# A change to a kernel

A Trainium2 kernel in raw Bass. Each change is traced through the code before it is run; then its result is given, and at the end why.

## The inputs

From the reference program:

~~~python
kernel_name = 'mk_perceiver_d1_seqx_r4_5c07e9'
~~~

The reference program's inputs, by name, type and shape:

~~~text
x: float32 [16, 64, 256]
ctx_1024: float32 [16, 256, 256]
L0_xattn_Wq: float32 [256, 256]
L0_xattn_Wk: float32 [256, 256]
L0_xattn_Wv: float32 [256, 256]
L0_attn_Wq: float32 [256, 256]
L0_attn_Wk: float32 [256, 256]
L0_attn_Wv: float32 [256, 256]
L0_attn_g_scale: float32 []
L0_ffn_gate_w: float32 [8, 256]
L0_ffn_lb_bias: float32 [8]
L0_ffn_expert_gate_w: float32 [8, 128, 256]
L0_ffn_expert_up_w: float32 [8, 128, 256]
L0_ffn_expert_down_w: float32 [8, 256, 128]
L0_ffn_shared_gate_w: float32 [256, 256]
L0_ffn_shared_up_w: float32 [256, 256]
L0_ffn_shared_down_w: float32 [256, 256]
~~~

## The kernel

This version passes the check below. Parts that the changes do not touch are left out, as marked.

~~~python
from contextlib import ExitStack
import concourse.bass as bass
from concourse import mybir
ALU = mybir.AluOpType
ACT = mybir.ActivationFunctionType
AX = mybir.AxisListType
F32 = mybir.dt.float32
F32R = mybir.dt.float32r
F16 = mybir.dt.float16
P = 128
D = 256
KC = D // P
BATCH = 16
SEQ = 64
CTX = 256
TOK = BATCH * SEQ
TILES = TOK // P
GB = P // SEQ
GK = GB * CTX
XH = 4
XD = D // XH
XP = XH // 2
SH = 16
SD = D // SH
SP_ = SH // 2
NE = 8
# ... lines 27 to 32 left out
HALF = TOK // 2
# ... lines 34 to 38 left out
LIFT = 8.317766166719343
# ... lines 40 to 50 left out
def build(nc, x, ctx_t, w_cross, w_self, g_scale, gate_w, lb_bias, w_ffn, ident32, ident16, rank, out):
    with ExitStack() as ctx:
        def sb(name, shape, dt=F32):
            return ctx.enter_context(nc.sbuf_tensor(name, shape, dt))
        def sem(name):
            return ctx.enter_context(nc.semaphore(name))
        id32 = sb("id32", [P, P])
        id16 = sb("id16", [P, P], F16)
        rank_sb = sb("rank_sb", [P, TILES, NE])
        ones = sb("ones", [P, P])
        minus_half = sb("minus_half", [P, 2 * SH])
        g_sb = sb("g_sb", [P, 1])
        g_shift = sb("g_shift", [P, 1])
        half_log = sb("half_log", [P, 1])
        bias_sb = sb("bias_sb", [NE, 1])
        bias_neg = sb("bias_neg", [NE, 1])
        gate_raw = sb("gate_raw", [P, KC, NE])
        gate_hl = [sb(f"gate_{n}", [P, KC, P], F32R) for n in ("hi", "lo")]
        xs = sb("xs", [P, TILES, D])
        wx_raw = sb("wx_raw", [P, 3, KC, D])
        wx = [sb(f"wx_{n}", [P, 3, KC, D], F32R) for n in ("hi", "lo")]
        ws_raw = sb("ws_raw", [P, KC, 3 * D])
        ws = [sb(f"ws_{n}", [P, KC, 3 * D], F32R) for n in ("hi", "lo")]
        stats = [sb(f"stats{n}", [P, TILES, 6]) for n in range(3)]
        meanvar = [sb(f"meanvar{n}", [P, TILES, 2]) for n in range(3)]
        veps = [sb(f"veps{n}", [P, TILES]) for n in range(3)]
        rstd = [sb(f"rstd{n}", [P, TILES]) for n in range(3)]
        xn1 = sb("xn1", [P, 2, D])
        xn2 = sb("xn2", [P, D])
        xn3 = sb("xn3", [P, D])
        lnt = [sb(f"lnt_{n}", [P, KC, TOK], F32R) for n in ("hi", "lo")]
        ln2t = [sb(f"ln2t_{n}", [P, KC, P], F32R) for n in ("hi", "lo")]
        ctx_raw = [sb(f"ctx_raw{n}", [P, KC, GK]) for n in range(2)]
        cx = [sb(f"cx_{n}", [P, 2, KC, GK], F32R) for n in ("hi", "lo")]
        qbd = [sb(f"qbd_{n}", [P, XP, BATCH, P], F32R) for n in ("hi", "lo")]
        kt = [sb(f"kt_{n}", [P, XP, GK], F32R) for n in ("hi", "lo")]
        vx = [sb(f"vx_{n}", [P, 2, GK // P, XH, XD + 1], F16) for n in ("hi", "lo")]
        negmax = sb("negmax", [P, TILES, GB, XP])
# ... lines 89 to 91 left out
        rsum = sb("rsum", [P, TILES, XH])
        att = sb("att", [P, D])
# ... lines 94 to 122 left out
        rcnt = sb("rcnt", [P, NE])
        wmean = sb("wmean", [P, NE])
        coef = sb("coef", [P, TILES, NE])
        wf_raw = [wx_raw[:, :, :, :].rearrange("p a c n -> p (a c n)")[:, n * WC:(n + 1) * WC] for n in range(2)]
        wf_own = [sb(f"wf_{n}", [P, 2, WC], F32R) for n in ("hi", "lo")]
        wf = [[wf_own[n][:, 0, :], wf_own[n][:, 1, :]]
              + [cx[n][:, u].rearrange("p c k -> p (c k)")[:, 0:WC] for u in range(2)] for n in range(2)]
        sg = p32[:, :, :, :].rearrange("p b m k -> p b (m k)")
        h32 = [sq[:, :], raw[:, :]]
        hh = [qbd[n][:, :, :, :].rearrange("p m b q -> p (m b q)").rearrange("p (u t) -> p u t", u=WBUF)
              for n in range(2)]
# ... lines 134 to 140 stand in the diff
        d_ctx = [sem(f"d_ctx{n}") for n in range(2)]
        d_wf = [sem(f"d_wf{n}") for n in range(2)]
        d_out = sem("d_out")
        zeroed = sem("zeroed")
        pool_veps = sem("pool_veps")
        rstd_ready = [sem(f"rstd{n}_ready") for n in range(3)]
        wx_hi, wx_lo = sem("wx_hi"), sem("wx_lo")
        ws_hi, ws_lo = sem("ws_hi"), sem("ws_lo")
        cx_hi, cx_lo = sem("cx_hi"), sem("cx_lo")
# ... lines 150 to 152 left out
        ln1_turned = sem("ln1_turned")
        q_done = sem("q_done")
        s_done, ss_done = sem("s_done"), sem("ss_done")
        k_done, v_done = sem("k_done"), sem("v_done")
        ln2_turned, ln3_turned = sem("ln2_turned"), sem("ln3_turned")
        p_turned, pv_done, spv_done = sem("p_turned"), sem("pv_done"), sem("spv_done")
# ... lines 159 to 170 left out
        const_ready = sem("const_ready")
        stat_ready = sem("stat_ready")
        ln_stats = [sem(f"ln{n}_stats") for n in range(3)]
        xn1_ready, xn2_ready, xn3_ready = sem("xn1_ready"), sem("xn2_ready"), sem("xn3_ready")
        ln1_lo, q_lo = sem("ln1_lo"), sem("q_lo")
        negmax_ready = sem("negmax_ready")
        unit_ready, stack_hi, stack_ready = sem("unit_ready"), sem("stack_hi"), sem("stack_ready")
        ln2_lo, ln3_lo = sem("ln2_lo"), sem("ln3_lo")
        k_lo, v_lo, sv_lo = sem("k_lo"), sem("v_lo"), sem("sv_lo")
        ss_sum, ss_ready = sem("ss_sum"), sem("ss_ready")
        rsum_ready, att_ready, x_cross = sem("rsum_ready"), sem("att_ready"), sem("x_cross")
        rsum2_ready, att2_ready, x_self = sem("rsum2_ready"), sem("att2_ready"), sem("x_self")
# ... lines 183 to 187 left out
        def tile_of(slot, lag):
            g = slot - lag
            return g if 0 <= g < TILES else None
# ... lines 191 to 205 stand in the diff
                if c == 0:
                    sp.wait_ge(wx_lo, 3)
                if c >= 2:
                    sp.wait_ge(wf_lo, c - 1)
                sp.dma_start(wf_raw[c % 2], w_ffn[c]).then_inc(d_wf[c % 2], 16)
            for g in range(1, TILES):
                if g == 2:
                    sp.dma_start(ws_raw[:, :, :], w_self).then_inc(d_ws, 16)
                if g in (4, 5):
                    load_chunk(g - 4)
                if g >= 2:
                    sp.wait_ge(cx_lo, g - 1)
                sp.dma_start(ctx_raw[g % 2][:, :, :], ctx_t[g]).then_inc(d_ctx[g % 2], 16)
            for c in range(2, CHUNKS):
                load_chunk(c)
            for n in range(TILES // 2):
                sp.wait_ge(x_ffn, downs_through(CHUNKS - 2) + 2 * n + 2)
                sp.dma_start(out.rearrange("(t p) d -> p t d", p=P)[:, 2 * n:2 * n + 2, :],
                             xs[:, 2 * n:2 * n + 2, :]).then_inc(d_out, 16)
            sp.wait_ge(d_out, 16 * (TILES // 2))
        @block.gpsimd
        def _(pool):
            def split_hi(dst, src):
                return pool.tensor_scalar(dst, src, 1.0, 0.0, ALU.mult, ALU.add)
            def inverse_std(n, g0, g1, stats_done):
                pool.wait_ge(ln_stats[n], stats_done)
                pool.tensor_scalar(veps[n][:, g0:g1], meanvar[n][:, g0:g1, 1], 1.0, EPS_LN, ALU.mult, ALU.add
                                   ).then_inc(pool_veps, 1)
                count["veps"] += 1
                pool.wait_ge(pool_veps, count["veps"])
                pool.tensor_tensor(rstd[n][:, g0:g1], veps[n][:, g0:g1], minus_half[:, 0:g1 - g0], ALU.pow
                                   ).then_inc(rstd_ready[n], g1 - g0)
            count = {"veps": 0}
            def context_hi(g):
                pool.wait_ge(d_ctx[g % 2], 16 * (g // 2 + 1))
                if g >= 2:
                    pool.wait_ge(v_done, (GK // P) * (g - 1))
                split_hi(cx[0][:, g % 2], ctx_raw[g % 2][:, :, :]).then_inc(cx_hi, 1)
            def context_lo(g):
                pool.wait_ge(cx_hi, g + 1)
                pool.tensor_tensor(cx[1][:, g % 2], ctx_raw[g % 2][:, :, :], cx[0][:, g % 2].bitcast(F32),
                                   ALU.subtract).then_inc(cx_lo, 1)
            def chunk_hi(c):
                pool.wait_ge(d_wf[c % 2], 16 * (c // 2 + 1))
                if c in (2, 3):
# ... lines 251 to 254 left out
            def early_chunk(c):
                chunk_hi(c)
                pool.wait_ge(wf_hi, c + 1)
                pool.tensor_tensor(wf[1][c % WBUF], wf_raw[c % 2], wf[0][c % WBUF].bitcast(F32), ALU.subtract
                                   ).then_inc(wf_lo, 1)
            def early_hidden_lo(k):
                c, half = STEPS[k]
                tokens = slice(half * HALF, (half + 1) * HALF)
                pool.wait_ge(s_done, GB * TILES)
# ... lines 264 to 288 stand in the diff
                g = tile_of(i, 1)
                if g is not None:
                    for b in range(GB):
# ... lines 292 to 294 left out
                        pool.tensor_tensor(ph[1][:, b], p32[:, b], ph[0][:, b], ALU.subtract).then_inc(p_lo, 1)
                g = tile_of(i, 4)
                if g is not None:
                    for b in range(GB):
# ... lines 299 to 301 left out
                        pool.tensor_tensor(sh[1][:, b], s32[:, b], sh[0][:, b], ALU.subtract).then_inc(s_lo, 1)
# ... lines 303 to 311 left out
                if g is not None:
# ... lines 313 to 316 left out
                    pool.tensor_tensor(newton[:, :], guess[:, :], guess[:, :], ALU.mult).then_inc(newton_step, 1)
                    pool.wait_ge(newton_step, 3 * g + 1)
                    pool.tensor_tensor(newton[:, :], newton[:, :], ssm[:, :], ALU.mult).then_inc(newton_step, 1)
# ... lines 320 to 338 left out
        def _(act):
            def keys_hi(g):
                for m in range(XP):
                    act.wait_ge(k_done, XP * g + m + 1)
                    act.copy(kt[0][:, m, :], bank(m)).then_inc(k_hi, 1)
            def values_hi(g):
                for n in range(2):
                    act.wait_ge(v_done, (GK // P) * g + 2 * n + 2)
                    act.copy(vx[0][:, g % 2, 2 * n:2 * n + 2, :, 0:XD],
                             bank(3 - n).rearrange("p (t h d) -> p t h d", t=2, h=XH)).then_inc(v_hi, 1)
# ... lines 349 to 355 left out
            def hidden_hi(k):
# ... lines 357 to 360 left out
                act.copy(hh[0][:, c % WBUF, half * HALF:(half + 1) * HALF], h32[k % 2]).then_inc(h_hi, 1)
            def router_exp(n):
# ... lines 363 to 388 stand in the diff
                    for b in range(GB):
                        act.wait_ge(negmax_ready, GB * g + b + 1)
                        if g >= 1:
                            act.wait_ge(p_lo, GB * (g - 1) + b + 1)
                        for m in range(XP):
                            ins = act.activation(p32[:, b, m], bank(4 + b)[:, m * CTX:(m + 1) * CTX], ACT.Exp,
                                                 bias=negmax[:, g, b, m:m + 1])
                        ins.then_inc(exp_done, 1)
                if 1 <= i < TILES:
                    keys_hi(i)
# ... lines 399 to 402 left out
                if g is not None:
                    for b in range(GB):
# ... lines 405 to 407 left out
                        act.activation(s32[:, b], bank(6 + b).rearrange("p (a q) -> p a q", q=SEQ), ACT.Exp,
                                       bias=g_shift[:, 0:1], scale=g_sb[:, 0:1]).then_inc(sexp_done, 1)
                if i == TILES + 3:
                    router_exp(0)
                    gate_activation(2)
# ... lines 413 to 418 stand in the diff
                if g2 is not None:
                    act.wait_ge(ln2_turned, g2 + 1)
                    act.copy(ln2t[0][:, :, :], bank(6)[:, D:2 * D].rearrange("p (c m) -> p c m", c=KC)
                             ).then_inc(ln2_hi, 1)
                if g3 is not None:
                    act.copy(lnt[0][:, :, g3 * P:(g3 + 1) * P], bank(6)[:, 0:D].rearrange("p (c m) -> p c m", c=KC)
                             ).then_inc(ln3_hi, 1)
                g = tile_of(i, 1)
                if g is not None:
                    for b in range(GB):
# ... lines 429 to 434 stand in the diff
                    act.copy(qt[:, :, :].rearrange("p a q -> p (a q)"), bank(7).bitcast(F16)
                             ).then_inc(qt_ready, 1)
                    act.wait_ge(k_turned, g + 1)
                    src = bank(1).bitcast(F16).rearrange("p (a b k) -> p a b k", a=SP_, b=GB)
                    for j in range(2):
                        rows = slice(j * 4 * SD, (j + 1) * 4 * SD)
                        act.copy(kbd[rows, :, :, j, :], src[rows]).then_inc(kbd_ready, 1)
                g = tile_of(i, 2)
                if g is not None:
# ... lines 444 to 446 left out
                        act.wait_ge(ss_sum, g)
                    act.activation(sq[:, :], bank(0), ACT.Square).then_inc(sq_ready, 1)
# ... lines 449 to 455 stand in the diff
                            act.copy(vbd[0][j * SEQ:(j + 1) * SEQ, g % 3, b, :, j, 0:SD], src[:, :, j]
                                     ).then_inc(sv_hi, 1)
# ... lines 458 to 478 left out
                    for half in range(2):
                        hidden_hi(step_of(c, half))
# ... lines 481 to 489 stand in the diff
                dve.wait_ge(rstd_ready[n], g + 1)
                dve.wait_ge(ln_stats[n], g + 1)
                dve.tensor_scalar(dst, xs[:, g, :], meanvar[n][:, g, 0:1], rstd[n][:, g:g + 1],
                                  ALU.subtract, ALU.mult).then_inc(ready, 1)
            def weights_lo(k, n):
                dve.wait_ge(wx_hi, k + 1)
                dve.tensor_tensor(wx[1][:, n], wx_raw[:, n], wx[0][:, n].bitcast(F32), ALU.subtract
                                  ).then_inc(wx_lo, 1)
            def keys_lo(g):
                for m in range(XP):
                    dve.wait_ge(k_hi, XP * g + m + 1)
                    dve.tensor_tensor(kt[1][:, m, :], bank(m), kt[0][:, m, :].bitcast(F32), ALU.subtract
                                      ).then_inc(k_lo, 1)
            def values_lo(g):
                for n in range(2):
                    dve.wait_ge(v_hi, 2 * g + n + 1)
                    view = (slice(None), g % 2, slice(2 * n, 2 * n + 2), slice(None), slice(0, XD))
                    dve.tensor_tensor(vx[1][view], bank(3 - n).rearrange("p (t h d) -> p t h d", t=2, h=XH),
                                      vx[0][view], ALU.subtract).then_inc(v_lo, 1)
            def context_lo(g):
                dve.wait_ge(cx_hi, g + 1)
                dve.tensor_tensor(cx[1][:, g % 2], ctx_raw[g % 2][:, :, :], cx[0][:, g % 2].bitcast(F32),
                                  ALU.subtract).then_inc(cx_lo, 1)
            def chunk_lo(c):
# ... lines 514 to 516 left out
                dve.tensor_tensor(wf[1][c % WBUF], wf_raw[c % 2], wf[0][c % WBUF].bitcast(F32),
                                  ALU.subtract).then_inc(wf_lo, 1)
            def ln1_part(n):
                dve.wait_ge(ln1_hi, n + 1)
                cols = slice(n * 2 * P, (n + 1) * 2 * P)
                dve.tensor_tensor(lnt[1][:, :, cols].rearrange("p c (t m) -> p t c m", t=2),
                                  bank(4 + n).rearrange("p (t c m) -> p t c m", t=2, c=KC),
                                  lnt[0][:, :, cols].bitcast(F32).rearrange("p c (t m) -> p t c m", t=2),
# ... lines 525 to 559 stand in the diff
                        dve.wait_ge(q_hi, 4 * half + 2 * m + j + 1)
# ... lines 561 to 574 stand in the diff
                if g >= 1:
                    dve.wait_ge(x_done, g)
                dve.tensor_tensor(scaled[:, :].rearrange("p (h d) -> p h d", h=heads), psum[:, :, 0:hd],
                                  rs[:, g, :].unsqueeze(2).to_broadcast([P, heads, hd]), ALU.mult
# ... lines 579 to 585 stand in the diff
                if k == 0:
                    dve.wait_ge(ss_sum, TILES)
                if k == 1:
# ... lines 589 to 592 left out
                dve.tensor_tensor(h32[k % 2], sg[:, k % 2], bank(gate_up_banks(k)[1]), ALU.mult
                                  ).then_inc(h_ready, 1)
            def hidden_lo(k):
# ... lines 596 to 600 left out
                dve.tensor_tensor(hh[1][:, c % WBUF, tokens], h32[k % 2],
                                  hh[0][:, c % WBUF, tokens].bitcast(F32), ALU.subtract).then_inc(h_lo, 1)
            def add_shared(half):
                for t in range(half * TILES // 2, (half + 1) * TILES // 2):
                    dve.wait_ge(down_done, 2 * (t // 2) + 2)
                    y = bank(4 + t % 4 // 2)[:, (t % 2) * D:(t % 2 + 1) * D]
                    dve.tensor_tensor(xs[:, t, :], y, xs[:, t, :], ALU.add).then_inc(x_ffn, 1)
            def add_expert(c):
                for t in range(TILES):
                    dve.wait_ge(down_done, downs_through(c - 1) + 2 * (t // 2) + 2)
                    dve.wait_ge(x_ffn, downs_through(c - 2) + t + 1 if c > SHARED else t + 1)
                    dve.scalar_tensor_tensor(out=xs[:, t, :], in0=bank(4 + t // 2)[:, (t % 2) * D:(t % 2 + 1) * D],
# ... lines 613 to 624 stand in the diff
                    dve.wait_ge(raw_ready, g + 1)
                    if g >= 1:
                        dve.wait_ge(stack_ready, 2 * g)
                    dve.tensor_tensor(unit[:, :, :, :].rearrange("p a h d -> p (a h) d"),
                                      raw[:, :].rearrange("p (h d) -> p h d", d=SD),
                                      rnorm[:, g % 2, :].unsqueeze(2).to_broadcast([P, 2 * SH, SD]), ALU.mult
# ... lines 631 to 639 left out
                if g is not None:
                    if g >= 1:
                        dve.wait_ge(ln2_turned, g)
                    normalize(1, g, xn2[:, :], xn2_ready)
                g = tile_of(i, 5)
                if g is not None:
# ... lines 646 to 653 stand in the diff
                    views = [stack[a][:, :, :, :].rearrange("p h (u w) d -> p h u w d", u=2) for a in range(2)]
                    his = [views[0][:, :, :, 0, :], views[1][:, :, 0, :, :]]
# ... lines 656 to 661 left out
                    for a in range(2):
                        dve.wait_ge(stack_hi, 2 * g + a + 1)
                        dve.tensor_tensor(los[a], twice[a], his[a], ALU.subtract).then_inc(stack_ready, 1)
# ... lines 665 to 668 left out
                if g is not None:
# ... lines 670 to 672 left out
                    dve.tensor_tensor(ln2t[1][:, :, :], bank(6)[:, D:2 * D].rearrange("p (c m) -> p c m", c=KC),
                                      ln2t[0][:, :, :].bitcast(F32), ALU.subtract).then_inc(ln2_lo, 1)
# ... lines 675 to 682 left out
                if g is not None:
                    cols = slice(g * P, (g + 1) * P)
                    dve.wait_ge(ln3_hi, g + 1)
                    dve.tensor_tensor(lnt[1][:, :, cols], bank(6)[:, 0:D].rearrange("p (c m) -> p c m", c=KC),
# ... lines 687 to 692 stand in the diff
                    if g >= 1:
                        dve.wait_ge(ss_ready, g)
                    dve.tensor_reduce(ss[:, :], sq[:, :].rearrange("p (h d) -> p h d", d=SD), AX.X, ALU.add
# ... lines 696 to 701 left out
                if g is not None:
                    dve.wait_ge(sv_hi, 4 * (g + 1))
                    for b in range(GB):
                        for j in range(2):
                            src = bank(6)[b * SEQ:(b + 1) * SEQ, 0:D].rearrange("p (a j d) -> p a j d", j=2, d=SD)
                            view = (slice(j * SEQ, (j + 1) * SEQ), g % 3, b, slice(None), j, slice(0, SD))
                            dve.tensor_tensor(vbd[1][view], src[:, :, j], vbd[0][view], ALU.subtract
# ... lines 709 to 711 left out
                g = tile_of(i, 4)
                if g is not None:
# ... lines 714 to 726 stand in the diff
                ins.then_inc(route, 1)
                count["route"] += 1
                dve.wait_ge(route, count["route"])
            def over_experts(a):
                return a[:, :].unsqueeze(2).to_broadcast([P, TILES, NE])
            def over_tiles(a):
                return a[:, :].unsqueeze(1).to_broadcast([P, TILES, NE])
            def pick_first(src, best, hot):
                step(dve.tensor_reduce(best[:, :], src[:, :, :], AX.X, ALU.max))
                step(dve.tensor_tensor(r1[:, :, :], src[:, :, :], over_experts(best), ALU.is_equal))
                step(dve.tensor_tensor(r1[:, :, :], r1[:, :, :], rank_sb[:, :, :], ALU.mult))
# ... lines 738 to 759 left out
            dve.tensor_tensor(tally[:, :, 0, :], r1[:, :, :], over_experts(rden), ALU.mult).then_inc(tally_ready, 1)
# ... lines 761 to 781 left out
        def _(pe):
            def product(dst, lhs, rhs, k):
                n = 0
                for c in range(k):
                    for a, b in PARTS:
# ... lines 787 to 798 stand in the diff
                        lambda b, c: wx[b][:, 2, c, :], KC).then_inc(v_done, 1)
            def gate_or_up(k, u):
# ... lines 801 to 805 left out
                if k == 1:
                    pe.wait_ge(att_ready, TILES) if u == 0 else pe.wait_ge(raw_ready, TILES)
# ... lines 808 to 820 left out
            def logits(n):
                product(bank(ROUTER_BANKS[n]), lambda a, c: gate_hl[a][:, c, :],
                        lambda b, c: lnt[b][:, c, n * HALF:(n + 1) * HALF], KC).then_inc(logits_done, 1)
            def down_shared(half):
# ... lines 825 to 829 left out
                for t in range(half * TILES // 2, (half + 1) * TILES // 2):
                    product(bank(4 + t % 4 // 2)[:, (t % 2) * D:(t % 2 + 1) * D],
                            lambda a, c: hh[a][:, c, t * P:(t + 1) * P],
                            lambda b, c: wf[b][c][:, 2 * KC * CH:], SHARED).then_inc(down_done, 1)
            def down(c):
                pe.wait_ge(h_lo, step_of(c, 1) + 1)
                for t in range(TILES):
                    pe.wait_ge(x_ffn, downs_through(c - 2) + 2 * (t // 2) + 2 if c > SHARED else TILES)
# ... lines 838 to 869 stand in the diff
                                         lambda a, c: qbd[a][:, m, GB * g + b, :],
                                         lambda r, c: kt[r][:, m, b * CTX:(b + 1) * CTX], 1)
                        mm.then_inc(s_done, 1)
                g = tile_of(i, 0)
                if g is not None:
# ... lines 875 to 878 left out
                    keys(g)
# ... lines 880 to 888 left out
                if g is not None:
                    pe.wait_ge(kbd_ready, 2 * (g + 1))
                    pe.wait_ge(qt_ready, g + 1)
                    for b in range(GB):
                        for a in range(SP_):
                            mm = pe.matmul(bank(6 + b)[:, a * SEQ:(a + 1) * SEQ], kbd[:, a, b, :, :],
                                           qt[:, a, b * SEQ:(b + 1) * SEQ], start=True, stop=True)
                        mm.then_inc(ss_done, 1)
# ... lines 897 to 900 left out
                if i == TILES + 3:
                    pe.wait_ge(const_ready, 10)
                    logits(0)
# ... lines 904 to 911 stand in the diff
                            pe.wait_ge(att2_ready, tile_of(i - 1, 4) + 1)
# ... lines 913 to 918 stand in the diff
                                                        (2, xn2, xn2_ready, 1, ln2_turned)):
                    g = tile_of(i, lag)
                    if g is not None:
                        pe.wait_ge(xn_ready, g + 1)
                        for c in range(KC):
                            o = (half * KC + c) * P
                            mm = pe.transpose(bank(6)[:, o:o + P], xn[:, c * P:(c + 1) * P], id32[:, :])
                        mm.then_inc(turned, 1)
                g = tile_of(i, 1)
                if g is not None:
                    for b in range(GB):
                        pe.wait_ge(p_lo, GB * g + b + 1)
                        v = bank(4 + b).bitcast(F16)
                        for s in range(2):
                            for c in range(KC):
                                for m in range(XP):
# ... lines 935 to 940 stand in the diff
                    for n, (st, b, turned) in enumerate(((stack[0], 7, q_turned), (stack[1], 1, k_turned))):
                        pe.wait_ge(stack_ready, 2 * g + n + 1)
                        v = bank(b).bitcast(F16)
                        flat = st[:, :, :, :].rearrange("p h u d -> p (h u d)")
                        for a in range(SP_):
                            mm = pe.transpose(v[:, a * P:(a + 1) * P], flat[:, a * P:(a + 1) * P], id16[:, :])
                        mm.then_inc(turned, 1)
                g = tile_of(i, 2)
                if g is not None:
                    pe.wait_ge(ws_lo, 1)
                    pe.wait_ge(ln2_lo, g + 1)
                    pe.wait_ge(k_lo, XP * (min(i, TILES - 1) + 1))
                    if g >= 1:
                        pe.wait_ge(raw_ready, g)
                    for b, lo, hi in ((0, 0, 2 * D), (6, 2 * D, 3 * D)):
                        if b == 6 and tile_of(i, 5) is not None:
                            pe.wait_ge(ln3_lo, tile_of(i, 5) + 1)
                        product(bank(b)[:, 0:hi - lo], lambda a, c: ln2t[a][:, c, :],
                                lambda r, c: ws[r][:, c, lo:hi], KC).then_inc(qkv_done, 1)
# ... lines 960 to 962 left out
                if g is not None:
# ... lines 964 to 967 left out
                    if i < TILES:
                        pe.wait_ge(v_lo, 2 * i + 1)
                    for b in range(GB):
                        for a in range(SP_):
                            w = 2 * (SD + 1)
                            mm = product(bank(3)[b * SEQ:(b + 1) * SEQ, a * w:(a + 1) * w],
                                         lambda s, c: sh[s][:, b, a, :],
                                         lambda r, c: vbd[r][:, g % 3, b, a, :, :], 1)
                    mm.then_inc(spv_done, 1)
# ... lines 977 to 979 left out
                if g is not None:
                    pe.wait_ge(pt_ready, GB * (g + 1))
                    pe.wait_ge(v_lo, 2 * (min(i, TILES - 1) + 1))
                    if g == 0:
                        pe.wait_ge(zeroed, 3)
                    else:
                        pe.wait_ge(att_ready, g)
                    for b in range(GB):
                        for h in range(XH):
                            mm = product(bank(2)[b * SEQ:(b + 1) * SEQ, h * (XD + 1):(h + 1) * (XD + 1)],
                                         lambda a, c: pt[:, b, a, c, h, :],
                                         lambda r, c: vx[r][:, g % 2, b * KC + c, h, :], KC)
                    mm.then_inc(pv_done, 1)
# ... lines 993 to 1015 left out
def kernel(x, ctx_1024, L0_xattn_Wq, L0_xattn_Wk, L0_xattn_Wv, L0_attn_Wq, L0_attn_Wk, L0_attn_Wv,
# ... lines 1017 to 1026 left out
    ctx_t = np.asarray(ctx_1024).reshape(TILES, GB, CTX, KC, P).transpose(0, 4, 3, 1, 2).reshape(TILES, P, KC, GK)
# ... lines 1028 to 1053 left out
~~~

## The check

Each version is built for the chip and then run in the instruction-level simulator with its race detector on. The run must end, and the outputs must be finite and agree with the reference within bounds. A version can fail by a data race, a semaphore race, a deadlock, NaN or inf, wrong values, a read of memory that it has not written, or a refusal by the build. The simulator fills memory that was never written with NaN and refuses most reads of bytes that still belong to an earlier tile. The race detector takes semaphore waits and drains, with what follows from them, as order. Queue order serves between TensorE's matmuls and transposes, except in the row-tile case below; on another engine it does not order a compute instruction's write after an earlier compute instruction's read, whatever the distance. It also counts as data races, when nothing orders them, two engines on one PSUM bank and 32-partition quadrant, reads included; two matmuls from different row tiles of one tiling mode into one bank and quadrant; and two Pool instructions in which different Q7 cores both read or both write the same 16 partitions, the cores being counted from each operand's start partition. A wait on an engine's compute instruction covers its earlier compute instructions. Most reads of SBUF or PSUM bytes last written under another tensor's name are refused, padding included.

## Change 1, to the kernel above

~~~diff
--- before.py
+++ after.py
@@ -134,7 +134,7 @@
         ps = ctx.enter_context(nc.psum_tensor("ps", [P, 8, 512], F32))
         def bank(b):
             return ps[:, b, :]
-        d_const = sem("d_const")
+        d_const, d_ident = sem("d_const"), sem("d_ident")
         d_x = [sem(f"d_x{n}") for n in range(2)]
         d_wx = [sem(f"d_wx{n}") for n in range(3)]
         d_ws = sem("d_ws")
@@ -191,15 +191,18 @@
         block = ctx.enter_context(nc.Block())
         @block.sync
         def _(sp):
-            sp.dma_start(wx_raw[:, 1], w_cross[:, 1]).then_inc(d_wx[1], 16)
-            sp.dma_start(ctx_raw[0][:, :, :], ctx_t[0]).then_inc(d_ctx[0], 16)
-            for n in range(2):
+            def load_x(n):
                 h = TILES // 2
                 sp.dma_start(xs[:, n * h:(n + 1) * h, :],
                              x.rearrange("(t p) d -> p t d", p=P)[:, n * h:(n + 1) * h, :]).then_inc(d_x[n], 16)
-            for n in (2, 0):
+            load_x(0)
+            sp.dma_start(ctx_raw[0][:, :, :], ctx_t[0]).then_inc(d_ctx[0], 16)
+            for n in (1, 0):
                 sp.dma_start(wx_raw[:, n], w_cross[:, n]).then_inc(d_wx[n], 16)
-            for dst, src in ((id32[:, :], ident32), (id16[:, :], ident16), (rank_sb[:, :, :], rank),
+            sp.dma_start(id32[:, :], ident32).then_inc(d_ident, 16)
+            sp.dma_start(wx_raw[:, 2], w_cross[:, 2]).then_inc(d_wx[2], 16)
+            load_x(1)
+            for dst, src in ((id16[:, :], ident16), (rank_sb[:, :, :], rank),
                              (g_sb[:, :], g_scale), (bias_sb[:, :], lb_bias), (gate_raw[:, :, :], gate_w)):
                 sp.dma_start(dst, src).then_inc(d_const, 16)
             def load_chunk(c):
@@ -264,25 +267,30 @@
                 pool.wait_ge(h_hi, k + 1)
                 pool.tensor_tensor(hh[1][:, c % WBUF, tokens], h32[k % 2],
                                    hh[0][:, c % WBUF, tokens].bitcast(F32), ALU.subtract).then_inc(h_lo, 1)
-            pool.memset(qbd[1][:, :, :, :].bitcast(F32), 0.0).then_inc(zeroed, 1)
+            def clear_queries(n, half):
+                b = BATCH // 2
+                pool.memset(qbd[n][:, :, half * b:(half + 1) * b, :].bitcast(F32), 0.0).then_inc(zeroed, 1)
+            clear_queries(1, 0)
             context_hi(0)
-            pool.wait_ge(const_ready, 2)
+            pool.wait_ge(const_ready, 1)
             inverse_std(0, 0, TILES // 2, TILES // 2)
-            inverse_std(0, TILES // 2, TILES, TILES)
             pool.memset(vx[1][:, :, :, :, XD:], 0.0).then_inc(zeroed, 1)
             pool.memset(vx[0][:, :, :, :, XD:], 1.0).then_inc(zeroed, 1)
             context_hi(1)
             context_lo(1)
+            inverse_std(0, TILES // 2, TILES, TILES)
+            for n in range(2):
+                clear_queries(n, 1)
             for n in range(2):
                 pool.memset(gate_hl[n][:, :, :].bitcast(F32), 0.0).then_inc(zeroed, 1)
             pool.memset(kbd[:, :, :, :, :].bitcast(F32), 0.0).then_inc(zeroed, 1)
             for n in range(2):
                 pool.memset(vbd[n][:, :, :, :, :, :], 0.0).then_inc(zeroed, 1)
-            pool.wait_ge(zeroed, 8)
+            pool.wait_ge(zeroed, 10)
             for j in range(2):
                 rows = slice(j * SEQ, (j + 1) * SEQ)
                 pool.memset(vbd[0][rows, :, :, :, j, SD:], 1.0).then_inc(zeroed, 1)
-                pool.wait_ge(zeroed, 9 + j)
+                pool.wait_ge(zeroed, 11 + j)
             pool.wait_ge(d_ws, 16)
             split_hi(ws[0][:, :, :], ws_raw[:, :, :]).then_inc(ws_hi, 1)
             for i in range(SLOTS):
@@ -363,26 +371,30 @@
                 act.wait_ge(logits_done, n + 1)
                 act.activation(et[:, n * HALF:(n + 1) * HALF], bank(ROUTER_BANKS[n])[0:NE, :], ACT.Exp,
                                bias=bias_neg[:, 0:1], scale=-1.0).then_inc(et_ready, 1)
-            act.preload_act_table_set("natural_log_exp_and_others")
-            for n in (1, 2, 0):
-                act.wait_ge(d_wx[n], 16)
-                act.copy(wx[0][:, n], wx_raw[:, n]).then_inc(wx_hi, 1)
-            keys_hi(0)
-            values_hi(0)
-            for n in range(TILES // 2):
+            def ln1_hi_part(n):
                 act.wait_ge(ln1_turned, 2 * (n + 1))
                 act.copy(lnt[0][:, :, n * 2 * P:(n + 1) * 2 * P].rearrange("p c (t m) -> p t c m", t=2),
                          bank(4 + n).rearrange("p (t c m) -> p t c m", t=2, c=KC)).then_inc(ln1_hi, 1)
-            act.wait_ge(zeroed, 1)
-            act.wait_ge(const_ready, 3)
-            for half in range(2):
+            def queries_hi(half):
+                if half == 0:
+                    act.wait_ge(const_ready, 3)
+                act.wait_ge(zeroed, 5 if half else 1)
                 for m in range(XP):
                     act.wait_ge(q_done, 2 * half + m + 1)
-                    src = bank(2 * half + m).rearrange("p (b q) -> p b q", q=SEQ)
+                    src = bank(6 + m).rearrange("p (b q) -> p b q", q=SEQ)
                     for j in range(2):
                         rows = slice(j * XD, (j + 1) * XD)
                         act.activation(qbd[0][rows, m, half * 8:half * 8 + 8, j * SEQ:(j + 1) * SEQ], src[rows],
                                        ACT.Copy, scale=XSCALE).then_inc(q_hi, 1)
+            act.preload_act_table_set("natural_log_exp_and_others")
+            for n in (1, 0, 2):
+                act.wait_ge(d_wx[n], 16)
+                act.copy(wx[0][:, n], wx_raw[:, n]).then_inc(wx_hi, 1)
+            keys_hi(0)
+            ln1_hi_part(0)
+            ln1_hi_part(1)
+            queries_hi(0)
+            values_hi(0)
             for i in range(SLOTS):
                 g = tile_of(i, 1)
                 if g is not None:
@@ -413,6 +425,9 @@
                     gate_activation(3)
                 if 1 <= i < TILES:
                     values_hi(i)
+                if i == 1:
+                    ln1_hi_part(2)
+                    ln1_hi_part(3)
                 g2, g3 = tile_of(i, 2), tile_of(i, 5)
                 if g3 is not None:
                     act.wait_ge(ln3_turned, g3 + 1)
@@ -429,6 +444,8 @@
                         act.wait_ge(p_turned, GB * g + b + 1)
                         act.copy(pt[:, b].rearrange("p s c h q -> p (s c h q)"), bank(4 + b).bitcast(F16)
                                  ).then_inc(pt_ready, 1)
+                if i == 1:
+                    queries_hi(1)
                 g = tile_of(i, 3)
                 if g is not None:
                     act.wait_ge(q_turned, g + 1)
@@ -449,7 +466,7 @@
                     act.copy(raw[:, :], bank(0)).then_inc(raw_ready, 1)
                     act.wait_ge(qkv_done, 2 * g + 2)
                     if g == 0:
-                        act.wait_ge(zeroed, 10)
+                        act.wait_ge(zeroed, 12)
                     for b in range(GB):
                         for j in range(2):
                             src = bank(6)[b * SEQ:(b + 1) * SEQ, 0:D].rearrange("p (a j d) -> p a j d", j=2, d=SD)
@@ -481,9 +498,11 @@
         @block.vector
         def _(dve):
             count = {"stat": 0, "route": 0}
-            def layernorm_stats(n, g):
+            def first_stats(n, g, x_done):
+                dve.wait_ge(x_done, g + 1)
                 dve.bn_stats(stats[n][:, g, :], xs[:, g, :]).then_inc(stat_ready, 1)
                 count["stat"] += 1
+            def last_stats(n, g):
                 dve.wait_ge(stat_ready, count["stat"])
                 dve.bn_aggr(meanvar[n][:, g, :], stats[n][:, g, :]).then_inc(ln_stats[n], 1)
             def normalize(n, g, dst, ready):
@@ -525,35 +544,24 @@
                                   ALU.subtract).then_inc(ln1_lo, 1)
             dve.memset(minus_half[:, :], -0.5).then_inc(const_ready, 1)
             dve.memset(ones[:, :], 1.0).then_inc(const_ready, 1)
-            dve.memset(qbd[0][:, :, :, :].bitcast(F32), 0.0).then_inc(const_ready, 1)
+            dve.memset(qbd[0][:, :, 0:BATCH // 2, :].bitcast(F32), 0.0).then_inc(const_ready, 1)
             dve.memset(half_log[:, :], HALF_LOG).then_inc(const_ready, 1)
-            weights_lo(0, 1)
-            context_lo(0)
-            weights_lo(1, 2)
-            for g in range(TILES):
-                dve.wait_ge(d_x[g // (TILES // 2)], 16)
-                layernorm_stats(0, g)
-            keys_lo(0)
-            weights_lo(2, 0)
-            for g in range(2):
-                normalize(0, g, xn1[:, g, :], xn1_ready)
-            values_lo(0)
-            for g in range(2, TILES):
-                dve.wait_ge(ln1_turned, g - 1)
+            def stats_of_half(half):
+                tiles = range(half * TILES // 2, (half + 1) * TILES // 2)
+                dve.wait_ge(d_x[half], 16)
+                for g in tiles:
+                    dve.bn_stats(stats[0][:, g, :], xs[:, g, :]).then_inc(stat_ready, 1)
+                count["stat"] += len(tiles)
+                dve.wait_ge(stat_ready, count["stat"])
+                for g in tiles:
+                    dve.bn_aggr(meanvar[0][:, g, :], stats[0][:, g, :]).then_inc(ln_stats[0], 1)
+            def first_norm(g):
+                if g >= 2:
+                    dve.wait_ge(ln1_turned, g - 1)
                 normalize(0, g, xn1[:, g % 2, :], xn1_ready)
-                if g % 2 == 1:
-                    ln1_part(g // 2 - 1)
-            ln1_part(TILES // 2 - 1)
-            dve.wait_ge(d_const, 16 * 6)
-            dve.tensor_scalar(g_shift[:, :], g_sb[:, :], -1.0, None, ALU.mult).then_inc(const_ready, 1)
-            dve.tensor_scalar(bias_neg[:, :], bias_sb[:, :], -1.0, None, ALU.mult).then_inc(const_ready, 1)
-            dve.wait_ge(const_ready, 6)
-            dve.tensor_tensor(g_shift[:, :], g_shift[:, :], g_sb[:, :], ALU.min).then_inc(const_ready, 1)
-            dve.wait_ge(const_ready, 7)
-            dve.tensor_scalar(g_shift[:, :], g_shift[:, :], LIFT, None, ALU.add).then_inc(const_ready, 1)
-            for half in range(2):
+            def queries_lo(half):
                 for m in range(XP):
-                    src = bank(2 * half + m).rearrange("p (b q) -> p b q", q=SEQ)
+                    src = bank(6 + m).rearrange("p (b q) -> p b q", q=SEQ)
                     for j in range(2):
                         rows = slice(j * XD, (j + 1) * XD)
                         view = (rows, m, slice(half * 8, half * 8 + 8), slice(j * SEQ, (j + 1) * SEQ))
@@ -561,14 +569,28 @@
                         dve.scalar_tensor_tensor(out=qbd[1][view], in0=src[rows], scalar=XSCALE,
                                                  in1=qbd[0][view].bitcast(F32), op0=ALU.mult, op1=ALU.subtract
                                                  ).then_inc(q_lo, 1)
-            dve.wait_ge(ws_hi, 1)
-            dve.tensor_tensor(ws[1][:, :, :], ws_raw[:, :, :], ws[0][:, :, :].bitcast(F32), ALU.subtract
-                              ).then_inc(ws_lo, 1)
-            dve.wait_ge(zeroed, 8)
-            dve.tensor_copy(gate_hl[0][:, :, 0:NE], gate_raw[:, :, :]).then_inc(const_ready, 1)
-            dve.wait_ge(const_ready, 9)
-            dve.tensor_tensor(gate_hl[1][:, :, 0:NE], gate_raw[:, :, :], gate_hl[0][:, :, 0:NE].bitcast(F32),
-                              ALU.subtract).then_inc(const_ready, 1)
+            stats_of_half(0)
+            weights_lo(0, 1)
+            context_lo(0)
+            weights_lo(1, 0)
+            first_norm(0)
+            first_norm(1)
+            first_norm(2)
+            first_norm(3)
+            ln1_part(0)
+            keys_lo(0)
+            ln1_part(1)
+            weights_lo(2, 2)
+            stats_of_half(1)
+            dve.wait_ge(d_const, 16 * 5)
+            dve.tensor_scalar(g_shift[:, :], g_sb[:, :], -1.0, None, ALU.mult).then_inc(const_ready, 1)
+            dve.tensor_scalar(bias_neg[:, :], bias_sb[:, :], -1.0, None, ALU.mult).then_inc(const_ready, 1)
+            dve.wait_ge(const_ready, 6)
+            dve.tensor_tensor(g_shift[:, :], g_shift[:, :], g_sb[:, :], ALU.min).then_inc(const_ready, 1)
+            dve.wait_ge(const_ready, 7)
+            dve.tensor_scalar(g_shift[:, :], g_shift[:, :], LIFT, None, ALU.add).then_inc(const_ready, 1)
+            queries_lo(0)
+            values_lo(0)
             def add_attention(g, psum, heads, hd, rs, scaled, rs_ready, scaled_ready, x_done):
                 dve.reciprocal(rs[:, g, :], psum[:, :, hd]).then_inc(rs_ready, 1)
                 dve.wait_ge(rs_ready, g + 1)
@@ -579,7 +601,10 @@
                                   ).then_inc(scaled_ready, 1)
                 dve.wait_ge(scaled_ready, g + 1)
                 dve.tensor_tensor(xs[:, g, :], xs[:, g, :], scaled[:, :], ALU.add).then_inc(x_done, 1)
-                dve.wait_ge(x_done, g + 1)
+            def negative_maxima(g, b):
+                dve.wait_ge(s_done, GB * g + b + 1)
+                dve.tensor_reduce(negmax[:, g, b, :], bank(4 + b).rearrange("p (m k) -> p m k", m=XP),
+                                  AX.X, ALU.max, negate=True).then_inc(negmax_ready, 1)
             def hidden(k):
                 dve.wait_ge(sg_ready, k + 1)
                 dve.wait_ge(up_done, k + 1)
@@ -613,12 +638,19 @@
                                              scalar=coef[:, t, c - SHARED:c - SHARED + 1], in1=xs[:, t, :],
                                              op0=ALU.mult, op1=ALU.add).then_inc(x_ffn, 1)
             for i in range(SLOTS):
-                g = tile_of(i, 1)
-                if g is not None:
-                    for b in range(GB):
-                        dve.wait_ge(s_done, GB * g + b + 1)
-                        dve.tensor_reduce(negmax[:, g, b, :], bank(4 + b).rearrange("p (m k) -> p m k", m=XP),
-                                          AX.X, ALU.max, negate=True).then_inc(negmax_ready, 1)
+                g, g1 = tile_of(i, 2), tile_of(i, 1)
+                if g is not None:
+                    dve.wait_ge(pv_done, g + 1)
+                    add_attention(g, bank(2)[:, 0:XH * (XD + 1)].rearrange("p (h d) -> p h d", h=XH), XH, XD,
+                                  rsum, att, rsum_ready, att_ready, x_cross)
+                if g1 is not None:
+                    negative_maxima(g1, 0)
+                if g is not None:
+                    first_stats(1, g, x_cross)
+                if g1 is not None:
+                    negative_maxima(g1, 1)
+                if g is not None:
+                    last_stats(1, g)
                 g = tile_of(i, 3)
                 if g is not None:
                     dve.wait_ge(rnorm_ready, g + 1)
@@ -646,8 +678,14 @@
                     if g >= 1:
                         dve.wait_ge(ln3_turned, g)
                     normalize(2, g, xn3[:, :], xn3_ready)
+                if i == 1:
+                    first_norm(4)
+                    first_norm(5)
                 if 1 <= i < TILES:
                     keys_lo(i)
+                if i == 1:
+                    first_norm(6)
+                    first_norm(7)
                 g = tile_of(i, 3)
                 if g is not None:
                     twice = [unit[:, a].unsqueeze(2).to_broadcast([P, SH, 2, SD]) for a in range(2)]
@@ -687,6 +725,18 @@
                                       lnt[0][:, :, cols].bitcast(F32), ALU.subtract).then_inc(ln3_lo, 1)
                 if 1 <= i < TILES:
                     values_lo(i)
+                if i == 1:
+                    ln1_part(2)
+                    ln1_part(3)
+                    queries_lo(1)
+                    dve.wait_ge(ws_hi, 1)
+                    dve.tensor_tensor(ws[1][:, :, :], ws_raw[:, :, :], ws[0][:, :, :].bitcast(F32), ALU.subtract
+                                      ).then_inc(ws_lo, 1)
+                    dve.wait_ge(zeroed, 7)
+                    dve.tensor_copy(gate_hl[0][:, :, 0:NE], gate_raw[:, :, :]).then_inc(const_ready, 1)
+                    dve.wait_ge(const_ready, 9)
+                    dve.tensor_tensor(gate_hl[1][:, :, 0:NE], gate_raw[:, :, :], gate_hl[0][:, :, 0:NE].bitcast(F32),
+                                      ALU.subtract).then_inc(const_ready, 1)
                 g = tile_of(i, 2)
                 if g is not None:
                     dve.wait_ge(sq_ready, g + 1)
@@ -714,13 +764,8 @@
                     dve.wait_ge(spv_done, g + 1)
                     add_attention(g, bank(3)[:, 0:SH * (SD + 1)].rearrange("p (h d) -> p h d", h=SH), SH, SD,
                                   rsum2, att2, rsum2_ready, att2_ready, x_self)
-                    layernorm_stats(2, g)
-                g = tile_of(i, 1)
-                if g is not None:
-                    dve.wait_ge(pv_done, g + 1)
-                    add_attention(g, bank(2)[:, 0:XH * (XD + 1)].rearrange("p (h d) -> p h d", h=XH), XH, XD,
-                                  rsum, att, rsum_ready, att_ready, x_cross)
-                    layernorm_stats(1, g)
+                    first_stats(2, g, x_self)
+                    last_stats(2, g)
                 if i == TILES + 3:
                     hidden(3)
             def step(ins):
@@ -787,12 +832,13 @@
                         mm = pe.matmul(dst, lhs(a, c), rhs(b, c), start=(n == 0), stop=(n == 3 * k - 1))
                         n += 1
                 return mm
-            pe.wait_ge(d_const, 16 * 6)
+            def key_pair(m, g):
+                product(bank(m), lambda a, c: wx[a][:, 1, c, m * P:(m + 1) * P],
+                        lambda b, c: cx[b][:, g % 2, c, :], KC).then_inc(k_done, 1)
             def keys(g):
                 pe.wait_ge(cx_lo, g + 1)
                 for m in range(XP):
-                    product(bank(m), lambda a, c: wx[a][:, 1, c, m * P:(m + 1) * P],
-                            lambda b, c: cx[b][:, g % 2, c, :], KC).then_inc(k_done, 1)
+                    key_pair(m, g)
             def values(t, g):
                 product(bank(3 - t // 2)[:, (t % 2) * D:(t % 2 + 1) * D],
                         lambda a, c: cx[a][:, g % 2, c, t * P:(t + 1) * P],
@@ -838,32 +884,38 @@
                     product(bank(4 + t // 2)[:, (t % 2) * D:(t % 2 + 1) * D],
                             lambda a, k: hh[a][:, c % WBUF, t * P:(t + 1) * P],
                             lambda b, k: wf[b][c % WBUF][:, 2 * KC * CH:], 1).then_inc(down_done, 1)
+            def turn_first_norm(g):
+                pe.wait_ge(xn1_ready, g + 1)
+                for c in range(KC):
+                    o = ((g % 2) * KC + c) * P
+                    mm = pe.transpose(bank(4 + g // 2)[:, o:o + P], xn1[:, g % 2, c * P:(c + 1) * P], id32[:, :])
+                mm.then_inc(ln1_turned, 1)
+            def queries(half):
+                pe.wait_ge(ln1_lo, 2 * (half + 1))
+                for m in range(XP):
+                    product(bank(6 + m),
+                            lambda a, c: wx[a][:, 0, c, m * P:(m + 1) * P],
+                            lambda b, c: lnt[b][:, c, half * HALF:(half + 1) * HALF], KC).then_inc(q_done, 1)
+            pe.wait_ge(cx_lo, 1)
             pe.wait_ge(wx_lo, 1)
-            keys(0)
+            for m in range(XP):
+                key_pair(m, 0)
+                if m == 0:
+                    pe.wait_ge(d_ident, 16)
+                for g in (2 * m, 2 * m + 1):
+                    turn_first_norm(g)
             pe.wait_ge(wx_lo, 2)
+            queries(0)
+            pe.wait_ge(wx_lo, 3)
             for t in range(GK // P):
                 values(t, 0)
-            pe.wait_ge(d_const, 16 * 6)
-            for t in range(TILES):
-                pe.wait_ge(xn1_ready, t + 1)
-                for c in range(KC):
-                    o = ((t % 2) * KC + c) * P
-                    mm = pe.transpose(bank(4 + t // 2)[:, o:o + P], xn1[:, t % 2, c * P:(c + 1) * P], id32[:, :])
-                mm.then_inc(ln1_turned, 1)
-            pe.wait_ge(wx_lo, 3)
-            for half in range(2):
-                pe.wait_ge(ln1_lo, 2 * (half + 1))
-                pe.wait_ge(k_lo, XP) if half == 0 else pe.wait_ge(v_lo, 2)
-                for m in range(XP):
-                    product(bank(2 * half + m),
-                            lambda a, c: wx[a][:, 0, c, m * P:(m + 1) * P],
-                            lambda b, c: lnt[b][:, c, half * HALF:(half + 1) * HALF], KC).then_inc(q_done, 1)
+            pe.wait_ge(d_const, 16 * 5)
             for i in range(1, SLOTS):
                 g = tile_of(i, 1)
                 if g is not None:
                     pe.wait_ge(k_lo, XP * (g + 1))
-                    if g == 0:
-                        pe.wait_ge(q_lo, 8)
+                    if g in (0, TILES // 2):
+                        pe.wait_ge(q_lo, 4 if g == 0 else 8)
                     for b in range(GB):
                         for m in range(XP):
                             mm = product(bank(4 + b)[:, m * CTX:(m + 1) * CTX],
@@ -904,8 +956,6 @@
                     gate_or_up(3, 1)
                 g = tile_of(i, 0)
                 if g is not None:
-                    if i == 1:
-                        pe.wait_ge(q_lo, 8)
                     pe.wait_ge(v_lo, 2 * g)
                     for t in range(GK // P):
                         if t == 0 and tile_of(i - 1, 4) is not None:
@@ -913,6 +963,12 @@
                         if t == 2 and tile_of(i - 1, 1) is not None:
                             pe.wait_ge(att_ready, tile_of(i - 1, 1) + 1)
                         values(t, g)
+                if i == 1:
+                    pe.wait_ge(q_lo, 4)
+                    for g in range(TILES // 2, TILES):
+                        turn_first_norm(g)
+                if i == 2:
+                    pe.wait_ge(q_lo, 8)
                 if tile_of(i, 4) is not None:
                     pe.wait_ge(sexp_done, GB * (tile_of(i, 4) + 1))
                 for lag, xn, xn_ready, half, turned in ((5, xn3, xn3_ready, 0, ln3_turned),
@@ -935,6 +991,8 @@
                                     o = ((s * KC + c) * XP + m) * P
                                     mm = pe.transpose(v[:, o:o + P], ph[s][:, b, m, c * P:(c + 1) * P], id16[:, :])
                         mm.then_inc(p_turned, 1)
+                if i == 1:
+                    queries(1)
                 g = tile_of(i, 3)
                 if g is not None:
                     pe.wait_ge(k_lo, XP * (min(i, TILES - 1) + 1))
~~~

### Trace

1. The diff, hunk by hunk.
- New semaphore `d_ident`.
- SP reorders its prologue: x half 0, `ctx_raw[0]`, wx 1 and 0, `id32` (on `d_ident`), wx 2, x half 1, then five constants.
- Pool clears `qbd` in halves, moves the second `inverse_std(0, ...)` after `context_lo(1)`, and renumbers `zeroed` to 10, 11, 12.
- ACT gains `ln1_hi_part` and `queries_hi`, loads wx as 1, 0, 2, reads queries from banks 6 and 7, and moves half 1 into slot 1.
- DVE splits the layernorm stats, puts `stats_of_half(0)` first, moves half 1, `ws_lo` and gate work into slot 1, and moves cross attention to lag 2 at the head of a slot.
- PE interleaves key pairs with transposes, and runs queries into banks 6 and 7, half 1 in slot 1. `d_const` waits become 80.

2. `d_const` and `d_ident`. Five DMAs remain on `d_const` (`id16`, `rank_sb`, `g_sb`, `bias_sb`, `gate_raw`), giving 80, which equals `16 * 5` on DVE and PE. The first use of `id32` follows `pe.wait_ge(d_ident, 16)`. Waits in left-out lines cannot be judged.

3. `zeroed`. Pool increments: `clear_queries(1, 0)` 1, vx 2 and 3, `clear_queries(0, 1)` 4, `clear_queries(1, 1)` 5, gate 6 and 7, `kbd` 8, `vbd` 9 and 10, ones rows 11 and 12. ACT waits 1 for half 0 and 5 for half 1; DVE waits 7 before the gate; ACT waits 12 before `vbd`. PE's `zeroed, 3` still means both `vx` columns. These counts agree.

4. `const_ready`. DVE memsets give 1 to 4, `g_shift` and `bias_neg` 5 and 6, min 7, add 8, gate 9 and 10. Pool needs only `minus_half`, value 1. ACT needs `qbd[0]` half 0, value 3. The values match the order.

5. `wx_lo`. ACT copies 1, 0, 2 and DVE calls `weights_lo(0, 1)`, `(1, 0)`, `(2, 2)`. PE waits 1 for keys (wx 1), 2 for queries (wx 0), 3 for values (wx 2). All increments come from DVE, so the wait values have one meaning each.

6. `cx_lo`, which has two incrementing engines. Context 0 is subtracted by DVE: `context_lo(0)` with `.then_inc(cx_lo, 1)`. Context 1 is subtracted by Pool: `context_lo(1)`, also `.then_inc(cx_lo, 1)`. Does something still force DVE's increment first?
Before the change, DVE ran `weights_lo(0, 1)`, `context_lo(0)`, `weights_lo(1, 2)` and only then the stats. Pool ran `inverse_std(0, 0, 4, 4)` and `inverse_std(0, 4, 8, 8)`, whose `pool.wait_ge(ln_stats[n], stats_done)` covered `context_lo(0)`, before it reached `context_lo(1)`. The order held through `ln_stats[0]`.
After the change, DVE runs `stats_of_half(0)` first, bringing `ln_stats[0]` to 4, then `weights_lo(0, 1)`, then `context_lo(0)`. Pool's only remaining `ln_stats[0]` wait ahead of `context_lo(1)` is for 4, met before `context_lo(0)` starts. The wait for 8 now stands after `context_lo(1)`.

7. The other waits on Pool's path to `context_lo(1)`: `d_ctx[0]` 16, `const_ready` 1 (first DVE memset), its own `pool_veps`, `d_ctx[1]` 16 and its own `cx_hi` 2. `v_done` is asked only for `g >= 2`. The DMA of `ctx_t[1]` is issued by SP at g = 1, where neither `load_chunk` nor the `cx_lo` wait applies. None comes after DVE's `context_lo(0)`, which itself can be held by `dve.wait_ge(wx_hi, 1)` behind ACT and the DMA of wx 1. The Trainium skill's architecture page says engines run in parallel and synchronise only through semaphores, so the two increments are unordered.

8. Who waits on the value? PE starts with `pe.wait_ge(cx_lo, 1)`, then `key_pair(0, 0)` reads `cx[1][:, 0]`. With Pool's increment first, `cx_lo` is 1 while that slot is not written by DVE. The following `wx_lo >= 1` covers only `weights_lo(0, 1)`, which stands before `context_lo(0)` on DVE. So nothing else protects that read. SP at g = 2 has `sp.wait_ge(cx_lo, 1)` and then overwrites `ctx_raw[0]`, which DVE's subtraction may still be reading. Both waits can be met by either increment.

9. Would the likely timing hide it? `ctx_t[1]` is queued late, so DVE probably increments first and values would probably be right. DMA arrival is not an order the detector takes, and no semaphore ties that arrival to DVE.

10. Remaining places: PSUM. `turn_first_norm(0..3)` uses banks 4 and 5; the slot 1 scores reuse them after `q_lo` 4, which follows `ln1_part(0)` and `(1)` on DVE, themselves behind ACT's reads. Tiles 4 to 7 write banks 6 and 7 after `q_lo` 4, when queries half 0 has been read. `queries(1)` waits `ln1_lo` 4. At slot 2, `q_lo` 8 precedes new use of bank 6. No conflict appears.

11. Deadlock. DVE `first_norm(3)` needs `ln1_turned` 2, given after `key_pair(0, 0)` and tiles 0 and 1; `keys_lo(0)` needs `k_done` 2, given after tile 1 is turned. ACT's `ln1_hi_part(0)` follows `keys_hi(0)`, which waits on nothing from `ln1_part`. In slot 1, `first_norm(4)` needs `rstd_ready` 5; Pool's second half gets `ln_stats[0]` 8 from `stats_of_half(1)` in DVE's prologue. The chain moves.

12. Attention move. The dropped `dve.wait_ge(x_done, g + 1)` reappears in `first_stats`, before `bn_stats` reads `xs`. Bank 2 stays guarded by `att_ready` before the values with t = 2. That hunk keeps its order.

13. Weighing: counts, banks and liveness trace clean. The certain fault is `cx_lo`: moving the stats ahead of `context_lo(0)`, and the second `inverse_std` behind `context_lo(1)`, removed the only order between the DVE and Pool increments. PE's wait for 1, and SP's, can be met by the wrong one. The unordered access to `cx[1][:, 0]` follows from the same cause; the forecast is that a semaphore race is reported first.

Verdict before the run: it fails with a semaphore race (chance of passing: 6 in 100).

### Result

The version failed with a semaphore race.

~~~text
SemaphoreRace: Pool (I-121) increments semaphore 123:cx_lo from 1 to 2 and is not ordered after SP (I-67)'s wait for it >= 1, which can be met by DVE (I-1012) (incremented it to 1) and also by this update: on hardware the wait may pass after either.
~~~

## Trying a fix

Steps 6 to 8 found this: Pool (I-121) is `context_lo(1)`, DVE (I-1012) is `context_lo(0)`, and SP (I-67) is the `g == 2` wait. Pool must be held behind DVE's increment; a wait at its call also serves PE's `wait_ge(cx_lo, 1)`.

~~~diff
--- before.py
+++ after.py
@@ -278,4 +278,5 @@
             pool.memset(vx[0][:, :, :, :, XD:], 1.0).then_inc(zeroed, 1)
             context_hi(1)
+            pool.wait_ge(cx_lo, 1)
             context_lo(1)
             inverse_std(0, TILES // 2, TILES, TILES)
~~~

Only DVE can raise `cx_lo` to 1 once Pool waits for it, so Pool's increment to 2 follows the one that SP and PE count. DVE reaches `context_lo(0)` needing only `cx_hi` 1 from Pool, issued earlier, so no cycle forms. No count or space changes. The remaining risk is a second fault in left-out slot code, hidden by this report, most likely around the moved attention; the printed waits look consistent. Chance of passing: 84 in 100.

The patched version passed the check.

The run confirms that Pool's wait for `cx_lo` at 1 removes the reported race and that no hidden fault stops the simulated kernel; the patched version was not run on a chip. It cures the fault. Pool's `context_lo(1)` can no longer run before DVE's `context_lo(0)` is done. By the printed lines, a separate semaphore for context 0 should also serve, with more waits to change (not run). The forecast's risk in left-out slot code was a guess.

## Why change 1 failed

A wait for at least 1 is unsafe when an increment it does not count is ordered neither after the wait nor after the increment it counted. Before the change, Pool's `ln_stats[0]` wait for 8, met by DVE work behind `context_lo(0)`, kept the two increments in order.

On a chip the values could come out wrong, since, as the Trainium skill's architecture page states, engines synchronise only through semaphores. If Pool came first, SP could reload `ctx_raw[0]` while DVE's subtraction still needs it, and PE could form keys before `cx[1][:, 0]` is written (not run).

The trace in hindsight. The verdict was right. Steps 6 and 7 decided it, by showing that Pool's waits before `context_lo(1)` no longer reach past DVE's `context_lo(0)`. Step 8 named the SP wait that the message reports, besides PE's. Step 9's "DVE probably increments first" agrees with the order that the message gives.

Step 2 leaves waits in left-out lines unjudged. The patched version's pass bears out steps 10 to 12 for the simulator only. The unordered access to `cx[1][:, 0]` named in step 13 is not in the patched version, since the added wait orders it.

To carry over. When a change reorders work on engines that increment one semaphore, check for each wait value that every increment the wait does not count is still ordered after the wait or after the increments that it counts; here the order had rested on unrelated `ln_stats` waits: the one for 4 came to be met before `context_lo(0)`, and the one for 8 moved behind `context_lo(1)`.
